# First raw Bass version of a fused attention-plus-MoE block: hand-written semaphores on five engines, expert work interleaved with the next token block's attention rounds

A Trainium2 kernel in raw Bass, reviewed for correctness before it was run.

## The reference

~~~python
import numpy as np
import jax
import jax.numpy as jnp
def _softmax(x, axis=-1):
    return jax.nn.softmax(x, axis=axis)
def _gelu(x):
    return jax.nn.gelu(x, approximate=True)
def _silu(x):
    return jax.nn.silu(x)
def _sigmoid(x):
    return jax.nn.sigmoid(x)
def _layernorm(x, axis=-1, eps=1e-05):
    m = jnp.mean(x, axis=axis, keepdims=True)
    v = jnp.var(x, axis=axis, keepdims=True)
    return (x - m) / jnp.sqrt(v + eps)
def _scatter_add(tgt, idx, src, axis=0):
    return tgt.at[idx].add(src)
def _segment_sum(src, seg, n):
    return jax.ops.segment_sum(src, seg, n)
kernel_name = 'mk_sandwich_d1_jaxref_r8_2fe901'
def setup_inputs(seed: int=0):
    np.random.seed(seed)
    _w = jnp.asarray
    def _L0_attn_setup():
        import jax, jax.numpy as jnp
        import numpy as np
        DIM = 128
        HEADS = 16
        HEAD_DIM = DIM // HEADS
        THRESH = 0.29514
        SHARP = 15.0
        LN_EPS = 1e-05
        NORM_EPS = 1e-12
        def _l2norm(t):
            n = jnp.sqrt(jnp.sum(t * t, axis=-1, keepdims=True))
            return t / jnp.maximum(n, NORM_EPS)
        key = jax.random.key(seed)
        ks = jax.random.split(key, 8)
        s = 1.0 / np.sqrt(DIM)
        sg = 1.0 / np.sqrt(HEAD_DIM)
        return {'x': jax.random.normal(ks[0], (2, 256, DIM), dtype=jnp.float32), 'Wq': jax.random.uniform(ks[1], (DIM, DIM), jnp.float32, -s, s), 'Wk': jax.random.uniform(ks[2], (DIM, DIM), jnp.float32, -s, s), 'Wv': jax.random.uniform(ks[3], (DIM, DIM), jnp.float32, -s, s), 'gq': jax.random.uniform(ks[4], (HEAD_DIM,), jnp.float32, -sg, sg), 'gk': jax.random.uniform(ks[5], (HEAD_DIM,), jnp.float32, -sg, sg), 'Wo': jax.random.uniform(ks[6], (DIM, DIM), jnp.float32, -s, s), 'bo': jax.random.uniform(ks[7], (DIM,), jnp.float32, -s, s), 'ln_w': jnp.ones((DIM,), jnp.float32), 'ln_b': jnp.zeros((DIM,), jnp.float32)}
    _L0_attn_in = _L0_attn_setup()
    def _L0_ffn_setup():
        import jax, jax.numpy as jnp
        import numpy as np
        B, S, D, F, E, K = (4, 256, 128, 512, 8, 2)
        FS = 128
        LN_EPS = 1e-05
        def _swiglu(x, gu_w, dn_w):
            gate, up = jnp.split(x @ gu_w, 2, axis=-1)
            gate = jnp.clip(gate, -10.0, 10.0)
            return jax.nn.silu(gate) * up @ dn_w
        key = jax.random.key(seed)
        ks = jax.random.split(key, 6)
        s = 0.02
        return {'x': jax.random.normal(ks[0], (B, S, D), jnp.float32), 'ln_gamma': jnp.ones((D,), jnp.float32), 'ln_beta': jnp.zeros((D,), jnp.float32), 'router_w': jax.random.normal(ks[1], (D, E), jnp.float32) * s, 'gate_up_w': jax.random.normal(ks[2], (E, D, 2 * F), jnp.float32) * s, 'down_w': jax.random.normal(ks[3], (E, F, D), jnp.float32) * s, 'shared_gate_up_w': jax.random.normal(ks[4], (D, 2 * FS), jnp.float32) * s, 'shared_down_w': jax.random.normal(ks[5], (FS, D), jnp.float32) * s}
    _L0_ffn_in = _L0_ffn_setup()
    _d = {'L0_attn_x': _L0_attn_in['x'], 'L0_attn_Wq': _L0_attn_in['Wq'], 'L0_attn_Wk': _L0_attn_in['Wk'], 'L0_attn_Wv': _L0_attn_in['Wv'], 'L0_attn_gq': _L0_attn_in['gq'], 'L0_attn_gk': _L0_attn_in['gk'], 'L0_attn_Wo': _L0_attn_in['Wo'], 'L0_attn_bo': _L0_attn_in['bo'], 'L0_attn_ln_w': _L0_attn_in['ln_w'], 'L0_attn_ln_b': _L0_attn_in['ln_b'], 'L0_ffn_ln_gamma': _L0_ffn_in['ln_gamma'], 'L0_ffn_ln_beta': _L0_ffn_in['ln_beta'], 'L0_ffn_router_w': _L0_ffn_in['router_w'], 'L0_ffn_gate_up_w': _L0_ffn_in['gate_up_w'], 'L0_ffn_down_w': _L0_ffn_in['down_w'], 'L0_ffn_shared_gate_up_w': _L0_ffn_in['shared_gate_up_w'], 'L0_ffn_shared_down_w': _L0_ffn_in['shared_down_w']}
    _x0 = _d['L0_attn_x']
    _d['L0_attn_x'] = jax.random.normal(jax.random.fold_in(jax.random.key(seed), 1), (1, 2048, 128), dtype=_x0.dtype)
    del _x0
    return _d
def reference(L0_attn_x, L0_attn_Wq, L0_attn_Wk, L0_attn_Wv, L0_attn_gq, L0_attn_gk, L0_attn_Wo, L0_attn_bo, L0_attn_ln_w, L0_attn_ln_b, L0_ffn_ln_gamma, L0_ffn_ln_beta, L0_ffn_router_w, L0_ffn_gate_up_w, L0_ffn_down_w, L0_ffn_shared_gate_up_w, L0_ffn_shared_down_w):
    def _L0_attn_ref(x, Wq, Wk, Wv, gq, gk, Wo, bo, ln_w, ln_b):
        import jax, jax.numpy as jnp
        import numpy as np
        DIM = 128
        HEADS = 16
        HEAD_DIM = DIM // HEADS
        THRESH = 0.29514
        SHARP = 15.0
        LN_EPS = 1e-05
        NORM_EPS = 1e-12
        def _l2norm(t):
            n = jnp.sqrt(jnp.sum(t * t, axis=-1, keepdims=True))
            return t / jnp.maximum(n, NORM_EPS)
        B, T, D = x.shape
        mu = jnp.mean(x, axis=-1, keepdims=True)
        var = jnp.mean((x - mu) ** 2, axis=-1, keepdims=True)
        x_norm = (x - mu) / jnp.sqrt(var + LN_EPS) * ln_w + ln_b
        def split_heads(t):
            return t.reshape(B, T, HEADS, HEAD_DIM).transpose(0, 2, 1, 3)
        q = _l2norm(split_heads(x_norm @ Wq))
        k = _l2norm(split_heads(x_norm @ Wk))
        v = split_heads(x @ Wv)
        align = jnp.einsum('bhtd,bhsd->bhts', q, k)
        resonance = jax.nn.sigmoid((align - THRESH) * SHARP)
        gate_q = jnp.einsum('bhtd,d->bht', q, gq)
        gate_k = jnp.einsum('bhsd,d->bhs', k, gk)
        modulation = resonance * gate_q[..., :, None] * gate_k[..., None, :]
        collapse = jnp.einsum('bhts,bhsd->bhtd', modulation, v)
        collapse = collapse.transpose(0, 2, 1, 3).reshape(B, T, D)
        return collapse @ Wo + bo
    def _L0_ffn_ref(x, ln_gamma, ln_beta, router_w, gate_up_w, down_w, shared_gate_up_w, shared_down_w):
        import jax, jax.numpy as jnp
        import numpy as np
        B, S, D, F, E, K = (4, 256, 128, 512, 8, 2)
        FS = 128
        LN_EPS = 1e-05
        def _swiglu(x, gu_w, dn_w):
            gate, up = jnp.split(x @ gu_w, 2, axis=-1)
            gate = jnp.clip(gate, -10.0, 10.0)
            return jax.nn.silu(gate) * up @ dn_w
        b, s, d = x.shape
        xf = x.reshape(-1, d)
        mu = jnp.mean(xf, axis=-1, keepdims=True)
        var = jnp.var(xf, axis=-1, keepdims=True)
        xn = (xf - mu) * jax.lax.rsqrt(var + LN_EPS) * ln_gamma + ln_beta
        logits = xn @ router_w
        probs = jax.nn.softmax(logits, axis=-1)
        topv, topi = jax.lax.top_k(probs, K)
        topv = topv / jnp.sum(topv, axis=-1, keepdims=True)
        comb = jnp.sum(jax.nn.one_hot(topi, E, dtype=xn.dtype) * topv[..., None], axis=1)
        out = jnp.zeros_like(xf)
        for e in range(E):
            out = out + comb[:, e:e + 1] * _swiglu(xn, gate_up_w[e], down_w[e])
        out = out + _swiglu(xn, shared_gate_up_w, shared_down_w)
        return out.reshape(b, s, d)
    x = L0_attn_x
    x = x + _layernorm(_L0_attn_ref(_layernorm(x, axis=-1), L0_attn_Wq, L0_attn_Wk, L0_attn_Wv, L0_attn_gq, L0_attn_gk, L0_attn_Wo, L0_attn_bo, L0_attn_ln_w, L0_attn_ln_b), axis=-1)
    x = x + _layernorm(_L0_ffn_ref(_layernorm(x, axis=-1), L0_ffn_ln_gamma, L0_ffn_ln_beta, L0_ffn_router_w, L0_ffn_gate_up_w, L0_ffn_down_w, L0_ffn_shared_gate_up_w, L0_ffn_shared_down_w), axis=-1)
    return x
_drawn_inputs = setup_inputs
def setup_inputs(seed=0):
    import zlib
    import numpy as np
    out = dict(_drawn_inputs(seed))
    spreads = {'L0_attn_ln_w': (1.0, 0.2),
     'L0_attn_ln_b': (0.0, 0.1),
     'L0_ffn_ln_gamma': (1.0, 0.2),
     'L0_ffn_ln_beta': (0.0, 0.1)}
    factors = {}
    for name, (base, spread) in spreads.items():
        noise = np.random.default_rng([zlib.crc32(name.encode()), seed]).standard_normal(out[name].shape)
        drawn = base * np.exp(spread * noise) if base else spread * noise
        out[name] = jnp.asarray(drawn.astype(out[name].dtype))
    for name, factor in factors.items():
        out[name] = (out[name] * factor).astype(out[name].dtype)
    return out
~~~

## The kernel

A first version; none has passed the check yet.

The kernel runs sigmoid attention and a top-2 mixture of eight experts plus a shared expert over 2048 tokens, in four blocks of 512. A prologue builds normalised q and k as fp16 hi/lo pairs. Then 64 score/value rounds per block run on the PE while projection, routing and 33 expert chunks of the previous block are slotted between rounds. Every engine has its own instruction stream, and monotonic semaphores, each incremented by one producer, order the streams. The gate/up weights are split into two float32r parts and multiplied in three passes to keep accuracy.

~~~python
from contextlib import ExitStack
import concourse.bass as bass
from concourse import mybir
P = 128
T = 2048
D = 128
H = 16
HD = D // H
SLOTS = 4
G = 4
NG = H // G
TB = 512
SUB = TB // P
NB = T // TB
ST = T // P
E = 8
F = 512
FC = F // P
NCH = E * FC + 1
GU = E * 2 * F + 2 * P
ROUNDS = NG * ST
SPL = 1024
NSPL = -(-GU // SPL)
THRESH, SHARP, EPS, NORM_EPS = 0.29514, 15.0, 1e-5, 1e-12
QK_SCALE = 64.0
RSQRT_MAGIC = 1597463007.0
F32 = mybir.dt.float32
F32R = mybir.dt.float32r
F16 = mybir.dt.float16
BF16 = mybir.dt.bfloat16
I32 = mybir.dt.int32
U32 = mybir.dt.uint32
ALU = mybir.AluOpType
ACT = mybir.ActivationFunctionType
AX_X = mybir.AxisListType.X
C_ID, C_MA, C_MB, C_IO = 0, P, 2 * P, 3 * P
V_LNW, V_LNB, V_GAM, V_BET, V_GQ, V_GK, V_BO = 0, 1, 2, 3, 4, 5, 5 + HD
NCONST, NVEC = 3 * P + E, 5 + HD + D
PRO_STEPS = 53
BLK_STEPS = 105
def chunk_round(c):
    return 7 + int(c * 1.6)
def build(nc, x, wqkv, vecs, consts, ident16, wo, router, gu, down, out):
    ctx = ExitStack()
    with ctx:
        def sb(name, shape, dt=F32):
            return ctx.enter_context(nc.sbuf_tensor(name, shape, dt))
        def sem(name):
            return ctx.enter_context(nc.semaphore(name))
        x_sb = sb("x_sb", [P, ST, D])
        const_sb = sb("const_sb", [P, NCONST])
        vec_sb = sb("vec_sb", [P, NVEC])
        id16 = sb("id16", [P, P], F16)
        w_qkv = sb("w_qkv", [P, 3 * D])
        wo_sb = sb("wo_sb", [P, NG, D])
        rw_sb = sb("rw_sb", [P, E])
        lnb_all = sb("lnb_all", [P, P])
        b_qk = sb("b_qk", [P, 2 * D])
        gu_hi = sb("gu_hi", [P, GU], F32R)
        gu_lo = sb("gu_lo", [P, GU], F32R)
        down_sb = sb("down_sb", [P, NCH, D])
        vg = sb("vg", [P, ST, H, HD])
        kT = sb("kT", [P, NG, T], F16)
        qT = sb("qT", [P, NG, TB], F16)
        q_pad = sb("q_pad", [P, NG, G, TB], F16)
        res = sb("res", [P, 2, G, TB])
        coll = sb("coll", [P, NG, TB])
        gate_q = sb("gate_q", [P, TB])
        gq_parts = sb("gq_parts", [P, 8])
        gq16 = sb("gq16", [P, 3], BF16)
        gm_a = sb("gm_a", [P, P], BF16)
        gm_b = sb("gm_b", [P, P], BF16)
        gm_t = sb("gm_t", [P, P])
        sig_bias = sb("sig_bias", [P, 1])
        tok = sb("tok", [P, SUB, D])
        xn_hi = sb("xn_hi", [P, TB], F32R)
        xn_lo = sb("xn_lo", [P, TB], F32R)
        comb_all = sb("comb_all", [P, 2, TB])
        bst = sb("bst", [P, SUB, 6])
        mv = sb("mv", [P, SUB, 2])
        small = sb("small", [P, 8, SUB])
        logit = sb("logit", [P, SUB, E])
        top = sb("top", [P, SUB, 8])
        topi = sb("topi", [P, SUB, 8], U32)
        topf = sb("topf", [P, SUB, 2])
        tdiff = sb("tdiff", [P, SUB])
        twt = sb("twt", [P, 2, SUB])
        hot = sb("hot", [P, 3, SUB, E])
        work = sb("work", [P, 12 * TB])
        gate_c = [work[:, n * TB:(n + 1) * TB] for n in (0, 1)]
        prod = [work[:, n * TB:(n + 1) * TB] for n in (2, 3)]
        sg = [work[:, n * TB:(n + 1) * TB] for n in (4, 5)]
        hid = [work[:, n * TB:(n + 1) * TB] for n in (6, 7)]
        x1 = work[:, 8 * TB:9 * TB].rearrange("p (s d) -> p s d", s=SUB)
        acc = work[:, 9 * TB:10 * TB]
        tmp = work[:, 10 * TB:11 * TB]
        xnT = work[:, 11 * TB:12 * TB]
        combT = tmp[0:E, :]
        raw_w = [work[:, n * SPL:(n + 1) * SPL] for n in (0, 1)]
        hT = work[:, 0:TB]
        raw = work[:, TB:4 * TB].rearrange("p (s n) -> p s n", s=SUB)
        qk = work[:, 4 * TB:6 * TB].rearrange("p (w n) -> p w n", w=2)
        sq = work[:, 6 * TB:8 * TB].rearrange("p (n d) -> p n d", d=HD)
        split = work[:, 8 * TB:12 * TB].bitcast(F16).rearrange(
            "p (w n s d) -> p w n s d", w=2, s=SLOTS, d=HD)
        ssq = sb("ssq", [P, 2, SUB * H])
        rn = sb("rn", [P, 2 * SUB * H])
        rn_t = sb("rn_t", [P, 2 * SUB * H])
        gk_s = sb("gk_s", [P, SUB * H])
        q_dram = nc.dram_tensor("q_dram", (NB, P, NG, TB), F16).ap()
        comb_dram = nc.dram_tensor("comb_dram", (E, TB), F32).ap()
        S = ctx.enter_context(nc.psum_tensor("S", [P, G, TB], F32))
        AV = ctx.enter_context(nc.psum_tensor("AV", [P, TB], F32))
        GB = ctx.enter_context(nc.psum_tensor("GB", [P, TB], F32))
        UB = ctx.enter_context(nc.psum_tensor("UB", [P, TB], F32))
        OB = ctx.enter_context(nc.psum_tensor("OB", [P, TB], F32))
        ident = const_sb[:, C_ID:C_ID + P]
        iota = const_sb[:, C_IO:C_IO + E]
        def col(n):
            return vec_sb[:, n:n + 1]
        in_x = sem("in_x")
        in_w = sem("in_w")
        in_down = sem("in_down")
        in_raw = sem("in_raw")
        zeroed = sem("zeroed")
        setup = sem("setup")
        bias_mm = sem("bias_mm")
        pro = sem("pro")
        h_ready = sem("h_ready")
        hT_mm = sem("hT_mm")
        hT_ready = sem("hT_ready")
        qkv_mm = sem("qkv_mm")
        raw_ready = sem("raw_ready")
        qk_ready = sem("qk_ready")
        sq_ready = sem("sq_ready")
        unit_ready = sem("unit_ready")
        hi_ready = sem("hi_ready")
        lo_ready = sem("lo_ready")
        vg_ready = sem("vg_ready")
        qk_tr = sem("qk_tr")
        qk_copied = sem("qk_copied")
        q_saved = sem("q_saved")
        q_staged = sem("q_staged")
        w_hi = sem("w_hi")
        w_lo = sem("w_lo")
        score_mm = sem("score_mm")
        sig_done = sem("sig_done")
        av_mm = sem("av_mm")
        gateb_mm = sem("gateb_mm")
        gateb_copied = sem("gateb_copied")
        coll_ready = sem("coll_ready")
        proj_mm = sem("proj_mm")
        blk = sem("blk")
        n2_ready = sem("n2_ready")
        n2_mm = sem("n2_mm")
        xn_ready = sem("xn_ready")
        router_mm = sem("router_mm")
        diff_ready = sem("diff_ready")
        twt_ready = sem("twt_ready")
        comb_ready = sem("comb_ready")
        combT_mm = sem("combT_mm")
        combT_ready = sem("combT_ready")
        comb_saved = sem("comb_saved")
        comb_in = [sem("comb_in0"), sem("comb_in1")]
        gate_mm = sem("gate_mm")
        up_mm = sem("up_mm")
        gate_clipped = sem("gate_clipped")
        prod_ready = sem("prod_ready")
        sg_ready = sem("sg_ready")
        hid_ready = sem("hid_ready")
        down_mm = sem("down_mm")
        acc_ready = sem("acc_ready")
        fin_mm = sem("fin_mm")
        fin_read = sem("fin_read")
        out_ready = sem("out_ready")
        out_saved = sem("out_saved")
        def rsqrt(link, v, y, t):
            link(nc.vector.tensor_scalar(t.bitcast(I32), v.bitcast(I32), 1, None, ALU.logical_shift_right))
            link(nc.vector.tensor_scalar(y.bitcast(I32), t.bitcast(I32), -1.0, RSQRT_MAGIC, ALU.mult, ALU.add))
            for _ in range(3):
                link(nc.vector.scalar_tensor_tensor(out=t, in0=y, scalar=-0.5, in1=y, op0=ALU.mult, op1=ALU.mult))
                link(nc.vector.tensor_tensor(t, t, v, ALU.mult))
                link(nc.vector.scalar_tensor_tensor(out=y, in0=t, scalar=1.5, in1=y, op0=ALU.add, op1=ALU.mult))
        class Steps:
            def __init__(self, eng, s, base):
                self.eng, self.s, self.base, self.n = eng, s, base, 0
            def count(self, ins):
                self.n += 1
                ins.then_inc(self.s, 1)
            def __call__(self, ins):
                self.count(ins)
                self.eng.wait_ge(self.s, self.base + self.n)
        def after_wait(eng):
            eng.wait_ge(in_w, 6 * 16)
        def wait(eng, s, value):
            if not isinstance(value, int) or value > 0:
                eng.wait_ge(s, value)
        block = ctx.enter_context(nc.Block())
        @block.sync
        def _(sp):
            for j in range(NB):
                sp.dma_start(x_sb[:, j * SUB:(j + 1) * SUB, :], x[:, j * SUB:(j + 1) * SUB, :]).then_inc(in_x, 16)
            for dst, src in ((const_sb, consts), (vec_sb, vecs), (id16, ident16), (w_qkv, wqkv),
                             (wo_sb, wo), (rw_sb, router)):
                sp.dma_start(dst[:], src).then_inc(in_w, 16)
            sp.dma_start(down_sb[:], down).then_inc(in_down, 16)
            with sp.Fori(0, NB) as i:
                sp.wait_ge(qk_copied, i * 4 + 2)
                sp.dma_start(q_dram[bass.ds(i, 1)].rearrange("o p g t -> (o p) g t"), qT[:]).then_inc(q_saved, 16)
            sp.wait_ge(q_saved, 16 * NB)
            sp.wait_ge(qk_copied, 4 * NB)
            sp.wait_ge(vg_ready, NB)
            for n in range(NSPL):
                w = min(SPL, GU - n * SPL)
                if n >= 2:
                    sp.wait_ge(w_lo, n - 1)
                sp.dma_start(raw_w[n % 2][:, 0:w], gu[:, n * SPL:n * SPL + w]).then_inc(in_raw, 16)
            def experts(i):
                sp.wait_ge(combT_ready, i)
                sp.dma_start(comb_dram, combT).then_inc(comb_saved, 16)
                sp.wait_ge(comb_saved, i * 16)
                for e in range(E):
                    if e >= 2:
                        sp.wait_ge(acc_ready, (i - 1) * (E + 1) + e - 1)
                    sp.dma_start(comb_all[:, e % 2, :], comb_dram[e, :].partition_broadcast(P)).then_inc(comb_in[e % 2], 16)
                sp.wait_ge(out_ready, i)
                sp.dma_start(out[:, bass.ds((i - 1) * SUB, SUB), :], tok[:]).then_inc(out_saved, 16)
            with sp.Fori(1, NB) as i:
                experts(i)
            experts(NB)
            sp.wait_ge(out_saved, 16 * NB)
            sp.wait_ge(q_staged, (NB + 1) * NG * 5 * 16)
        @block.gpsimd
        def _(pool):
            nc.gpsimd.memset(q_pad[:].rearrange("p g j t -> p (g j t)").bitcast(F32), 0.0).then_inc(zeroed, 1)
            for n in range(NSPL):
                a, w = n * SPL, min(SPL, GU - n * SPL)
                pool.wait_ge(in_raw, 16 * (n + 1))
                nc.gpsimd.tensor_scalar(gu_hi[:, a:a + w], raw_w[n % 2][:, 0:w], 1.0, 0.0, ALU.mult, ALU.add).then_inc(w_hi, 1)
                pool.wait_ge(w_hi, n + 1)
                nc.gpsimd.tensor_tensor(gu_lo[:, a:a + w], raw_w[n % 2][:, 0:w], gu_hi[:, a:a + w].bitcast(F32),
                                        ALU.subtract).then_inc(w_lo, 1)
            def experts(i):
                for c in range(NCH):
                    n = (i - 1) * NCH + c
                    pool.wait_ge(prod_ready, n + 1)
                    pool.wait_ge(sg_ready, n + 1)
                    wait(pool, down_mm, n - 1 if c >= 2 or not isinstance(i, int) or i > 1 else 0) if c >= 2 else (
                        pool.wait_ge(down_mm, (i - 1) * NCH))
                    nc.gpsimd.tensor_tensor(hid[c % 2], prod[c % 2], sg[c % 2], ALU.mult).then_inc(hid_ready, 1)
            with pool.Fori(1, NB) as i:
                experts(i)
            experts(NB)
        @block.scalar
        def _(act):
            with act.Fori(0, NB) as i:
                act.wait_ge(hT_mm, i + 1)
                nc.scalar.activation(hT, UB[:], ACT.Copy).then_inc(hT_ready, 1)
                for j in range(SUB):
                    act.wait_ge(qkv_mm, i * SUB + j + 1)
                    nc.scalar.activation(raw[:, j, :], (GB, OB)[j % 2][:, 0:3 * D], ACT.Copy).then_inc(raw_ready, 1)
                act.wait_ge(qk_ready, i * SUB + SUB)
                nc.scalar.activation(sq, qk.rearrange("p w n -> p (w n)").rearrange("p (n d) -> p n d", d=HD),
                                     ACT.Square).then_inc(sq_ready, 1)
                act.wait_ge(unit_ready, i + 1)
                for w, slots in ((0, slice(0, 3, 2)), (1, slice(0, 2))):
                    for part in (0, 1):
                        s = slots.start + part * (slots.step or 1)
                        nc.scalar.activation(split[:, w, :, s, :], qk[:, w, :].rearrange("p (n d) -> p n d", d=HD),
                                             ACT.Copy).then_inc(hi_ready, 1)
                for b in range(4):
                    dst = qT[:] if b < 2 else kT[:, :, bass.ds(i * TB, TB)]
                    g = 2 * (b % 2)
                    if b == 0:
                        act.wait_ge(q_saved, i * 16)
                    act.wait_ge(qk_tr, i * 4 + b + 1)
                    nc.scalar.activation(dst[:, g:g + 2, :], (UB, OB)[b % 2][:].bitcast(F16).rearrange("p (g t) -> p g t", g=2),
                                         ACT.Copy).then_inc(qk_copied, 1)
            act.wait_ge(q_saved, 16 * NB)
            act.wait_ge(zeroed, 1)
            def stage(b, g):
                src = q_dram[bass.ds(b, 1)].rearrange("o p g t -> (o p) g t") if not isinstance(b, int) else q_dram[b]
                for j in range(G):
                    r = slice(32 * j, 32 * j + 32)
                    act.dma_start(q_pad[r, g, j, :], src[r, g, :]).then_inc(q_staged, 16)
                act.dma_start(qT[:, g, :], src[:, g, :]).then_inc(q_staged, 16)
            for g in range(NG):
                stage(0, g)
            def silu(i, c):
                n = (i - 1) * NCH + c
                act.wait_ge(gate_clipped, n + 1)
                if c >= 2:
                    act.wait_ge(hid_ready, n - 1)
                nc.scalar.activation(sg[c % 2], gate_c[c % 2], ACT.Sigmoid).then_inc(sg_ready, 1)
            def top_weights(i):
                act.wait_ge(diff_ready, i)
                nc.scalar.activation(twt[:, 0, :], tdiff[:], ACT.Sigmoid, scale=-1.0).then_inc(twt_ready, 1)
                nc.scalar.activation(twt[:, 1, :], tdiff[:], ACT.Sigmoid).then_inc(twt_ready, 1)
            def rounds(i, experts):
                for k in range(ROUNDS):
                    for half in (0, 1):
                        act.wait_ge(score_mm, i * 2 * ROUNDS + 2 * k + half + 1)
                        if half == 0:
                            wait(act, av_mm, i * ROUNDS + k - 1)
                        nc.scalar.activation(
                            res[:, k % 2, 2 * half:2 * half + 2, :].rearrange("p h t -> p (h t)"),
                            S[:, 2 * half:2 * half + 2, :].rearrange("p h t -> p (h t)"), ACT.Sigmoid,
                            bias=sig_bias[:, 0:1], scale=SHARP / (QK_SCALE * QK_SCALE)).then_inc(sig_done, 1)
                    g, s = k // ST, k % ST
                    if s == 10:
                        act.wait_ge(gateb_mm, i * NG + g + 1)
                        wait(act, coll_ready, i * NG + g)
                        nc.scalar.activation(gate_q[:], GB[:], ACT.Copy, scale=1.0 / QK_SCALE).then_inc(gateb_copied, 1)
                    if s == 1 and g > 0:
                        act.wait_ge(score_mm, i * 2 * ROUNDS + 2 * g * ST)
                        act.wait_ge(gateb_mm, i * NG + g)
                        stage((i + 1) % NB, g - 1)
                    if experts:
                        if k == 7:
                            top_weights(i)
                        for c in range(NCH):
                            if chunk_round(c) == k:
                                silu(i, c)
                act.wait_ge(gateb_mm, i * NG + NG)
                stage((i + 1) % NB, NG - 1)
            act.wait_ge(setup, 1)
            rounds(0, False)
            with act.Fori(1, NB) as i:
                rounds(i, True)
            top_weights(NB)
            for c in range(NCH):
                silu(NB, c)
        @block.tensor
        def _(pe):
            pe.wait_ge(in_w, 6 * 16)
            pe.wait_ge(setup, 3)
            nc.tensor.matmul(GB[:, 0:2 * D], lnb_all[:], w_qkv[:, 0:2 * D], start=True, stop=True).then_inc(bias_mm, 1)
            pe.wait_ge(setup, 5)
            with pe.Fori(0, NB) as i:
                pe.wait_ge(h_ready, i * SUB + SUB)
                pe.wait_ge(qk_copied, i * 4)
                for j in range(SUB):
                    mm = nc.tensor.transpose(UB[:, j * P:(j + 1) * P], tok[:, j, :], ident)
                mm.then_inc(hT_mm, 1)
                pe.wait_ge(hT_ready, i + 1)
                for j in range(SUB):
                    if j >= 2:
                        pe.wait_ge(raw_ready, i * SUB + j - 1)
                    nc.tensor.matmul((GB, OB)[j % 2][:, 0:3 * D], hT[:, j * P:(j + 1) * P], w_qkv[:],
                                     start=True, stop=True).then_inc(qkv_mm, 1)
                pe.wait_ge(raw_ready, i * SUB + SUB)
                pe.wait_ge(hi_ready, i * 4 + 4)
                for b in range(4):
                    pe.wait_ge(lo_ready, i * 2 + b // 2 + 1)
                    if b >= 2:
                        pe.wait_ge(qk_copied, i * 4 + b - 1)
                    bank = (UB, OB)[b % 2][:].bitcast(F16)
                    for gg in (0, 1):
                        for j in range(SUB):
                            n = j * H + (2 * (b % 2) + gg) * G
                            mm = nc.tensor.transpose(
                                bank[:, gg * TB + j * P:gg * TB + (j + 1) * P],
                                split[:, b // 2, n:n + G, :, :].rearrange("p n s d -> p (n s d)"), id16[:])
                    mm.then_inc(qk_tr, 1)
            pe.wait_ge(qk_copied, 4 * NB)
            pe.wait_ge(vg_ready, NB)
            pe.wait_ge(in_down, 16)
            def scores(i, k):
                g, s = k // ST, k % ST
                if s == 0:
                    pe.wait_ge(q_staged, (i * NG + g + 1) * 5 * 16)
                for j in range(G):
                    if j % 2 == 0:
                        wait(pe, sig_done, i * 2 * ROUNDS + 2 * k + j // 2 - 1)
                    mm = nc.tensor.matmul(S[:, j, :], kT[:, g, s * P:(s + 1) * P], q_pad[:, g, j, :], start=True, stop=True)
                    if j % 2 == 1:
                        mm.then_inc(score_mm, 1)
            def values(i, k):
                g, s = k // ST, k % ST
                if s == 0:
                    wait(pe, coll_ready, i * NG + g)
                for j in range(G):
                    if j % 2 == 0:
                        pe.wait_ge(sig_done, i * 2 * ROUNDS + 2 * k + j // 2 + 1)
                    mm = nc.tensor.matmul(AV[32 * j:32 * j + HD, :], vg[:, s, G * g + j, :], res[:, k % 2, j, :],
                                          start=s == 0, stop=s == ST - 1)
                mm.then_inc(av_mm, 1)
            def gate_rows(i, g, before):
                pe.wait_ge(*before)
                nc.tensor.matmul(GB[:], gm_a[:], qT[:, g, :], start=True, stop=False)
                nc.tensor.matmul(GB[:], gm_b[:], qT[:, g, :], start=False, stop=True).then_inc(gateb_mm, 1)
            def project(i):
                pe.wait_ge(coll_ready, i * NG)
                pe.wait_ge(gateb_copied, i * NG)
                for j in range(SUB):
                    for g in range(NG):
                        mm = nc.tensor.matmul(GB[:, j * D:(j + 1) * D], coll[:, g, j * P:(j + 1) * P], wo_sb[:, g, :],
                                              start=g == 0, stop=g == NG - 1)
                mm.then_inc(proj_mm, 1)
            def turn_tokens(i):
                pe.wait_ge(n2_ready, i)
                for j in range(SUB):
                    mm = nc.tensor.transpose(UB[:, j * P:(j + 1) * P], tok[:, j, :], ident)
                mm.then_inc(n2_mm, 1)
            def route(i):
                pe.wait_ge(xn_ready, i * 3)
                for j in range(SUB):
                    mm = nc.tensor.matmul(GB[:, j * E:(j + 1) * E], xnT[:, j * P:(j + 1) * P], rw_sb[:], start=True, stop=True)
                mm.then_inc(router_mm, 1)
            def turn_comb(i):
                pe.wait_ge(comb_ready, i)
                for j in range(SUB):
                    mm = nc.tensor.matmul(GB[0:E, j * P:(j + 1) * P], hot[:, 2, j, :], ident, start=True, stop=True)
                mm.then_inc(combT_mm, 1)
            def three_passes(bank, a):
                for n, (w, v) in enumerate(((gu_hi, xn_hi), (gu_hi, xn_lo), (gu_lo, xn_hi))):
                    mm = nc.tensor.matmul(bank[:], w[:, a:a + P], v[:], start=n == 0, stop=n == 2)
                return mm
            def gate_up(i, c, gate_reader):
                n = (i - 1) * NCH + c
                a, gap = (c // FC * 2 * F + c % FC * P, F) if c < E * FC else (E * 2 * F, P)
                pe.wait_ge(*gate_reader)
                three_passes(GB, a).then_inc(gate_mm, 1)
                if c >= 2:
                    hidden_out(i, c - 2)
                if c == 0:
                    pe.wait_ge(xn_ready, i * 3)
                else:
                    pe.wait_ge(prod_ready, n)
                three_passes(UB, a + gap).then_inc(up_mm, 1)
            def hidden_out(i, c):
                pe.wait_ge(hid_ready, (i - 1) * NCH + c + 1)
                if c % FC == 0:
                    pe.wait_ge(acc_ready, (i - 1) * (E + 1) + c // FC)
                nc.tensor.matmul(OB[:], down_sb[:, c, :], hid[c % 2], start=c % FC == 0,
                                 stop=c % FC == FC - 1 or c == NCH - 1).then_inc(down_mm, 1)
            def turn_out(i):
                pe.wait_ge(acc_ready, i * (E + 1))
                for j in range(SUB):
                    mm = nc.tensor.transpose(UB[:, j * P:(j + 1) * P], acc[:, j * P:(j + 1) * P], ident)
                mm.then_inc(fin_mm, 1)
            def extras(i, k, attention):
                g, s = k // ST, k % ST
                if k == 0:
                    project(i)
                if k == 4:
                    turn_tokens(i)
                if k == 5:
                    route(i)
                if k == 6:
                    turn_comb(i)
            def chunk_at(i, k, gate_reader):
                for c in range(NCH):
                    if chunk_round(c) == k:
                        gate_up(i, c, gate_reader)
                        return gate_clipped, (i - 1) * NCH + c + 1
                return gate_reader
            def rounds(i, experts):
                reader = (gateb_copied, i * NG) if experts else (qk_copied, 4 * NB)
                for k in range(ROUNDS):
                    scores(i, k)
                    if experts:
                        extras(i, k, True)
                        if k == 6:
                            reader = (combT_ready, i)
                        reader = chunk_at(i, k, reader)
                        if k == chunk_round(NCH - 1) + 1:
                            hidden_out(i, NCH - 2)
                        if k == chunk_round(NCH - 1) + 2:
                            hidden_out(i, NCH - 1)
                        if k == ROUNDS - 1:
                            turn_out(i)
                    if k % ST == 9:
                        gate_rows(i, k // ST, reader)
                        reader = (gateb_copied, i * NG + k // ST + 1)
                    if k > 0:
                        values(i, k - 1)
                values(i, ROUNDS - 1)
            pe.wait_ge(setup, 8)
            rounds(0, False)
            pe.wait_ge(w_lo, NSPL)
            with pe.Fori(1, NB) as i:
                rounds(i, True)
            project(NB)
            turn_tokens(NB)
            route(NB)
            turn_comb(NB)
            reader = (combT_ready, NB)
            for c in range(NCH):
                gate_up(NB, c, reader)
                reader = (gate_clipped, (NB - 1) * NCH + c + 1)
            hidden_out(NB, NCH - 2)
            hidden_out(NB, NCH - 1)
            turn_out(NB)
        @block.vector
        def _(dve):
            v = nc.vector
            v.memset(sig_bias[:], -SHARP * THRESH).then_inc(setup, 1)
            v.memset(AV[:], 0.0).then_inc(setup, 1)
            dve.wait_ge(in_w, 6 * 16)
            v.tensor_copy(lnb_all[:], col(V_LNB).to_broadcast([P, P])).then_inc(setup, 1)
            dve.wait_ge(bias_mm, 1)
            v.tensor_copy(b_qk[:], GB[:, 0:2 * D]).then_inc(setup, 1)
            v.tensor_scalar(w_qkv[:, 0:2 * D], w_qkv[:, 0:2 * D], col(V_LNW), None, ALU.mult).then_inc(setup, 1)
            v.tensor_copy(gq16[:, 0:1], col(V_GQ)).then_inc(setup, 1)
            dve.wait_ge(setup, 6)
            setup_n = Steps(dve, pro, 0)
            setup_n(v.tensor_tensor(gq_parts[:, 0:1], col(V_GQ), gq16[:, 0:1], ALU.subtract))
            setup_n(v.tensor_copy(gq16[:, 1:2], gq_parts[:, 0:1]))
            setup_n(v.tensor_tensor(gq_parts[:, 1:2], gq_parts[:, 0:1], gq16[:, 1:2], ALU.subtract))
            setup_n(v.tensor_copy(gq16[:, 2:3], gq_parts[:, 1:2]))
            setup_n(v.tensor_copy(gq_parts[:, 2:5], gq16[:, 0:3]))
            setup_n(v.tensor_scalar(gm_t[:], const_sb[:, C_MA:C_MA + P], gq_parts[:, 2:3], None, ALU.mult))
            v.scalar_tensor_tensor(out=gm_a[:], in0=const_sb[:, C_MB:C_MB + P], scalar=gq_parts[:, 3:4], in1=gm_t[:],
                                   op0=ALU.mult, op1=ALU.add).then_inc(setup, 1)
            v.tensor_scalar(gm_b[:], const_sb[:, C_MA:C_MA + P], gq_parts[:, 4:5], None, ALU.mult).then_inc(setup, 1)
            SETUP = setup_n.n
            dve.wait_ge(in_x, 16 * NB)
            s_var, s_r1, s_r2, s_t, s_v2 = (small[:, n, :] for n in range(5))
            def stats(link, src):
                for j in range(SUB):
                    ins = v.bn_stats(bst[:, j, :], src(j))
                    if j < SUB - 1:
                        link.count(ins)
                    else:
                        link(ins)
                after_wait(dve)
                for j in range(SUB):
                    ins = v.bn_aggr(mv[:, j, :], bst[:, j, :])
                    if j < SUB - 1:
                        link.count(ins)
                    else:
                        link(ins)
            def twice(link):
                link(v.tensor_scalar(s_var, mv[:, :, 1], EPS, None, ALU.add))
                rsqrt(link, s_var, s_r1, s_t)
                link(v.tensor_tensor(s_t, s_r1, s_r1, ALU.mult))
                link(v.tensor_tensor(s_v2, s_t, mv[:, :, 1], ALU.mult))
                link(v.tensor_scalar(s_v2, s_v2, EPS, None, ALU.add))
                rsqrt(link, s_v2, s_r2, s_t)
            with dve.Fori(0, NB) as i:
                link = Steps(dve, pro, i * PRO_STEPS + SETUP)
                stats(link, lambda j: x_sb[:, bass.ds(i * SUB + j, 1), :].rearrange("p o d -> p (o d)"))
                twice(link)
                dve.wait_ge(hT_mm, i)
                for j in range(SUB):
                    v.tensor_scalar(tok[:, j, :], x_sb[:, bass.ds(i * SUB + j, 1), :].rearrange("p o d -> p (o d)"),
                                    mv[:, j, 0:1], s_r1[:, j:j + 1], ALU.subtract, ALU.mult).then_inc(h_ready, 1)
                for j in range(SUB):
                    dve.wait_ge(raw_ready, i * SUB + j + 1)
                    if j == 0:
                        dve.wait_ge(hi_ready, i * 4)
                    v.scalar_tensor_tensor(
                        out=qk[:, :, j * D:(j + 1) * D], in0=raw[:, j, 0:2 * D].rearrange("p (w n) -> p w n", w=2),
                        scalar=s_r2[:, j:j + 1], in1=b_qk[:].rearrange("p (w n) -> p w n", w=2),
                        op0=ALU.mult, op1=ALU.add).then_inc(qk_ready, 1)
                dve.wait_ge(qk_ready, i * SUB + SUB)
                dve.wait_ge(sq_ready, i + 1)
                ss = ssq[:].rearrange("p w n -> p (w n)")
                link(v.tensor_reduce(ss, sq, AX_X, ALU.add))
                link(v.tensor_scalar(ss, ss, NORM_EPS * NORM_EPS, None, ALU.max))
                rsqrt(link, ss, rn[:], rn_t[:])
                link(v.tensor_scalar(rn[:], rn[:], QK_SCALE, None, ALU.mult))
                both = qk.rearrange("p w n -> p (w n)").rearrange("p (n d) -> p n d", d=HD)
                v.tensor_tensor(both, both, rn[:].unsqueeze(2).to_broadcast([P, 2 * SUB * H, HD]), ALU.mult).then_inc(unit_ready, 1)
                dve.wait_ge(unit_ready, i + 1)
                unit_k = qk[:, 1, :].rearrange("p (n d) -> p n d", d=HD)
                unit_q = qk[:, 0, :].rearrange("p (n d) -> p n d", d=HD)
                gk = vec_sb[:, V_GK:V_GK + HD].unsqueeze(1).to_broadcast([P, SUB * H, HD])
                link(v.tensor_tensor(sq[:, 0:SUB * H, :], unit_k, gk, ALU.mult))
                link(v.tensor_reduce(gk_s[:], sq[:, 0:SUB * H, :], AX_X, ALU.add))
                link(v.tensor_scalar(gk_s[:], gk_s[:], 1.0 / QK_SCALE, None, ALU.mult))
                v.tensor_tensor(vg[:, bass.ds(i * SUB, SUB), :, :],
                                raw[:, :, 2 * D:3 * D].rearrange("p s (h d) -> p s h d", d=HD),
                                gk_s[:].rearrange("p (s h) -> p s h", s=SUB).unsqueeze(3).to_broadcast([P, SUB, H, HD]),
                                ALU.mult).then_inc(vg_ready, 1)
                dve.wait_ge(hi_ready, i * 4 + 4)
                for w, unit, los in ((0, unit_q, (1, 3)), (1, unit_k, (2, 3))):
                    link(v.tensor_tensor(split[:, w, :, los[0], :], unit, split[:, w, :, 0, :], ALU.subtract))
                    v.tensor_copy(split[:, w, :, los[1], :], split[:, w, :, los[0], :]).then_inc(lo_ready, 1)
                assert link.n == PRO_STEPS, link.n
            def collapse(i, g):
                dve.wait_ge(av_mm, i * ROUNDS + (g + 1) * ST)
                dve.wait_ge(gateb_copied, i * NG + g + 1)
                if g == 0:
                    wait(dve, proj_mm, i)
                v.tensor_tensor(coll[:, g, :], AV[:], gate_q[:], ALU.mult).then_inc(coll_ready, 1)
            def attention_out(i, link):
                wait(dve, out_saved, (i - 1) * 16)
                dve.wait_ge(proj_mm, i)
                bo = vec_sb[:, V_BO:V_BO + D].unsqueeze(1).to_broadcast([P, SUB, D])
                link(v.tensor_tensor(tok[:], GB[:].rearrange("p (s d) -> p s d", s=SUB), bo, ALU.add))
                stats(link, lambda j: tok[:, j, :])
                link(v.tensor_scalar(s_var, mv[:, :, 1], EPS, None, ALU.add))
                rsqrt(link, s_var, s_r1, s_t)
                for j in range(SUB):
                    link(v.tensor_scalar(tok[:, j, :], tok[:, j, :], mv[:, j, 0:1], s_r1[:, j:j + 1], ALU.subtract, ALU.mult))
                link(v.tensor_tensor(x1, tok[:], x_sb[:, bass.ds((i - 1) * SUB, SUB), :], ALU.add))
                stats(link, lambda j: x1[:, j, :])
                twice(link)
                link(v.tensor_tensor(s_r1, s_r1, s_r2, ALU.mult))
                for j in range(SUB):
                    ins = v.tensor_scalar(tok[:, j, :], x1[:, j, :], mv[:, j, 0:1], s_r1[:, j:j + 1], ALU.subtract, ALU.mult)
                    if j < SUB - 1:
                        link(ins)
                    else:
                        ins.then_inc(n2_ready, 1)
            def expert_in(i):
                dve.wait_ge(n2_mm, i)
                v.tensor_scalar(xnT, UB[:], col(V_GAM), col(V_BET), ALU.mult, ALU.add).then_inc(xn_ready, 1)
                dve.wait_ge(xn_ready, i * 3 - 2)
                v.tensor_copy(xn_hi[:], xnT).then_inc(xn_ready, 1)
                dve.wait_ge(xn_ready, i * 3 - 1)
                v.tensor_tensor(xn_lo[:], xnT, xn_hi[:].bitcast(F32), ALU.subtract).then_inc(xn_ready, 1)
            def choose(i, link):
                dve.wait_ge(router_mm, i)
                link(v.tensor_copy(logit[:], GB[:, 0:SUB * E].rearrange("p (s e) -> p s e", s=SUB)))
                after_wait(dve)
                for j in range(SUB):
                    ins = v.max(top[:, j, :], logit[:, j, :])
                    if j < SUB - 1:
                        link.count(ins)
                    else:
                        link(ins)
                v.tensor_tensor(tdiff[:], top[:, :, 1], top[:, :, 0], ALU.subtract).then_inc(diff_ready, 1)
                for j in range(SUB):
                    ins = v.max_index(topi[:, j, :], top[:, j, :], logit[:, j, :])
                    if j < SUB - 1:
                        link.count(ins)
                    else:
                        link(ins)
                link(v.tensor_copy(topf[:], topi[:, :, 0:2]))
                for n in (0, 1):
                    link(v.tensor_tensor(hot[:, n], iota.unsqueeze(1).to_broadcast([P, SUB, E]),
                                         topf[:, :, n:n + 1].to_broadcast([P, SUB, E]), ALU.is_equal))
            def combine(i, link):
                dve.wait_ge(twt_ready, i * 2)
                for n in (0, 1):
                    link(v.tensor_tensor(hot[:, n], hot[:, n], twt[:, n, :].unsqueeze(2).to_broadcast([P, SUB, E]), ALU.mult))
                v.tensor_tensor(hot[:, 2], hot[:, 0], hot[:, 1], ALU.add).then_inc(comb_ready, 1)
                dve.wait_ge(combT_mm, i)
                v.tensor_copy(combT, GB[0:E, :]).then_inc(combT_ready, 1)
            def hidden(i, c):
                n = (i - 1) * NCH + c
                dve.wait_ge(gate_mm, n + 1)
                if c >= 2:
                    dve.wait_ge(sg_ready, n - 1)
                v.tensor_scalar(gate_c[c % 2], GB[:], 10.0, -10.0, ALU.min, ALU.max).then_inc(gate_clipped, 1)
                dve.wait_ge(up_mm, n + 1)
                dve.wait_ge(gate_clipped, n + 1)
                if c >= 2:
                    dve.wait_ge(hid_ready, n - 1)
                v.tensor_tensor(prod[c % 2], gate_c[c % 2], UB[:], ALU.mult).then_inc(prod_ready, 1)
            def add_expert(i, e, link):
                n = (i - 1) * (E + 1)
                dve.wait_ge(down_mm, (i - 1) * NCH + min((e + 1) * FC, NCH))
                if e < E:
                    dve.wait_ge(comb_in[e % 2], ((i - 1) * (E // 2) + e // 2 + 1) * 16)
                if e == 0:
                    v.tensor_tensor(acc, OB[:], comb_all[:, 0, :], ALU.mult).then_inc(acc_ready, 1)
                elif e < E:
                    link(v.tensor_tensor(tmp, OB[:], comb_all[:, e % 2, :], ALU.mult))
                    dve.wait_ge(acc_ready, n + e)
                    v.tensor_tensor(acc, acc, tmp, ALU.add).then_inc(acc_ready, 1)
                else:
                    dve.wait_ge(acc_ready, n + e)
                    v.tensor_tensor(acc, acc, OB[:], ALU.add).then_inc(acc_ready, 1)
            def finish(i, link):
                dve.wait_ge(fin_mm, i)
                stats(link, lambda j: UB[:, j * P:(j + 1) * P])
                link(v.tensor_scalar(s_var, mv[:, :, 1], EPS, None, ALU.add))
                rsqrt(link, s_var, s_r1, s_t)
                for j in range(SUB):
                    v.tensor_scalar(tok[:, j, :], UB[:, j * P:(j + 1) * P], mv[:, j, 0:1], s_r1[:, j:j + 1],
                                    ALU.subtract, ALU.mult).then_inc(fin_read, 1)
                dve.wait_ge(fin_read, i * SUB)
                v.tensor_tensor(tok[:], tok[:], x1, ALU.add).then_inc(out_ready, 1)
            def rounds(i, experts):
                link = Steps(dve, blk, (i - 1) * BLK_STEPS) if experts else None
                for k in range(ROUNDS):
                    if experts:
                        if k == 0:
                            attention_out(i, link)
                        if k == 5:
                            expert_in(i)
                        if k == 6:
                            choose(i, link)
                            combine(i, link)
                        for c in range(NCH):
                            if chunk_round(c) == k:
                                hidden(i, c)
                                if c >= 5 and c % FC == 1:
                                    add_expert(i, c // FC - 1, link)
                        if k == chunk_round(NCH - 1) + 1:
                            add_expert(i, E - 1, link)
                        if k == chunk_round(NCH - 1) + 2:
                            add_expert(i, E, link)
                    if k % ST == 0 and k > 0:
                        collapse(i, k // ST - 1)
                collapse(i, NG - 1)
                if experts:
                    finish(i, link)
                    assert link.n == BLK_STEPS, link.n
            rounds(0, False)
            with dve.Fori(1, NB) as i:
                rounds(i, True)
            link = Steps(dve, blk, (NB - 1) * BLK_STEPS)
            attention_out(NB, link)
            expert_in(NB)
            choose(NB, link)
            combine(NB, link)
            for c in range(NCH):
                hidden(NB, c)
                if c >= 5 and c % FC == 1:
                    add_expert(NB, c // FC - 1, link)
            add_expert(NB, E - 1, link)
            add_expert(NB, E, link)
            finish(NB, link)
def _layout(inputs):
    import numpy as np
    a = {k[3:]: np.asarray(v) for k, v in inputs.items()}
    f = np.float32
    rows = np.arange(P)
    same_head = rows[:, None] // 32 == rows[None, :] // 32
    first = (rows[:, None] % 32) < 16
    consts = np.concatenate([np.eye(P), same_head & first, same_head & ~first,
                             np.broadcast_to(np.arange(E), (P, E))], axis=1).astype(f)
    gq = np.tile(a["attn_gq"], P // HD)[:, None]
    gk = np.broadcast_to(a["attn_gk"], (P, HD))
    bo = np.broadcast_to(a["attn_bo"], (P, D))
    vecs = np.concatenate([a["attn_ln_w"][:, None], a["attn_ln_b"][:, None], a["ffn_ln_gamma"][:, None],
                           a["ffn_ln_beta"][:, None], gq, gk, bo], axis=1)
    wo = np.zeros((G, 32, NG, D), f)
    wo[:, :HD] = a["attn_Wo"].reshape(NG, G, HD, D).transpose(1, 2, 0, 3)
    gu = np.concatenate([a["ffn_gate_up_w"].transpose(1, 0, 2).reshape(D, E * 2 * F), a["ffn_shared_gate_up_w"]], axis=1)
    down = np.concatenate([a["ffn_down_w"].reshape(E * FC, P, D), a["ffn_shared_down_w"][None]]).transpose(1, 0, 2)
    return {
        "x": a["attn_x"].reshape(ST, P, D).transpose(1, 0, 2),
        "wqkv": np.concatenate([a["attn_Wq"], a["attn_Wk"], a["attn_Wv"]], axis=1),
        "vecs": vecs, "consts": consts, "ident16": np.eye(P, dtype=np.float16),
        "wo": wo.reshape(P, NG, D), "router": a["ffn_router_w"], "gu": gu, "down": down,
    }
def kernel(**inputs):
    import numpy as _np
    import concourse.bacc as _bacc
    from concourse import mybir as _mybir
    from concourse.bass_utils import run_bass_kernel_spmd as _run
    nc = _bacc.Bacc("TRN2", target_bir_lowering=False, num_devices=1)
    arrays, args = {}, []
    for name, a in _layout(inputs).items():
        a = _np.ascontiguousarray(a)
        arrays[f"in_{name}"] = a
        args.append(nc.dram_tensor(f"in_{name}", a.shape, _mybir.dt.from_np(a.dtype), kind="ExternalInput").ap())
    args.append(nc.dram_tensor("out_0", (P, ST, D), _mybir.dt.float32, kind="ExternalOutput").ap())
    build(nc, *args)
    r = _run(nc, [arrays], core_ids=[0])
    got = r.results[0]["out_0"]
    return got.transpose(1, 0, 2).reshape(1, T, D)
~~~

## The check

The check is the build for the chip, then a run in the instruction-level simulator with its race detector on. The run must end, and the outputs must be finite and agree with the reference within bounds. The ways it can end:

A. it passes
B. a data race: two accesses to the same memory (SBUF, PSUM or DRAM) that nothing orders, a PSUM bank conflict among them
C. a semaphore race: a wait that different increments can meet, or an increment or clear that is not ordered with a wait and can change what the wait sees
D. deadlock or hang: instructions wait on each other for ever, whether the build finds the cycle, the simulator stops, or the run times out
E. NaN or inf turns up in an output or on the way
F. wrong values: finite, but they differ from the reference by more than the check allows
G. a read of memory that was never written or still holds another tile's data, or an access out of bounds
H. the build refuses the kernel: no space, an operand or instruction that the hardware rules do not allow, or a check of the builder such as low-precision accumulation
I. the chip stops the program with an error

## The review, before the run

**Space.** The SBUF tensors sum to about 210,700 bytes per partition. The Trainium skill's SBUF page gives about 208 KiB (212,992 bytes) usable, so they fit narrowly. PSUM is S (4 banks) plus AV, GB, UB and OB, exactly 8. There are 57 semaphores.

**Step counts.**
- Prologue: 8 + 26 + 14 + 3 + 2 = 53, which matches `PRO_STEPS`.
- Block: 64 (attention_out) + 12 + 2 + 7 + 20 = 105, which matches `BLK_STEPS`.

**Prologue.**
- `tok` is guarded by `hT_mm`, `qk` by `hi_ready`, `qT` by `q_saved`, and `split` by ACT's earlier `qk_tr` waits.
- UB and OB reuse is covered by `raw_ready` and `qk_copied`.
- `raw_w` overlays `hT` and `raw`; SP waits for `vg_ready` and `qk_copied` first. No cycle was found.

**Attention rounds.**
- S is guarded by `sig_done` 2k-1 and 2k, and `res` by `av_mm` k-1.
- AV is guarded by `coll_ready`, and `gate_q` by `coll_ready` i*NG+g.
- The AV rows the matmuls never write are zeroed by the memset.
- Restaging `q_pad` and `qT` waits for that group's scores and gate rows. The `q_staged` total of 1600 matches 100 DMAs.

**Expert buffers.** `gate_c`, `prod`, `sg` and `hid` are each gated two chunks back. `GB` passes along the `reader` chain; the gate rounds 9, 25, 41 and 57 hold no chunk.

**Numerics.** The hi/lo slots give all four q·k products, and 64·64 is undone in the sigmoid scale. The top-2 weights as sigmoid(±difference) equal the renormalised softmax. The double layernorm folds correctly.

**DMA semaphores.** `in_raw` has two loads in flight, and `pool.wait_ge(in_raw, 16 * (n + 1))` separates them by count only. The first four `stage(0, g)` calls put 20 DMAs on `q_staged` while PE waits for 80. The Trainium skill's DMA page says such a wait can be met by the later DMA's increments. `comb_in` is split by slot, but these two are not. Whether the detector treats one queue's DMAs as ordered is not settled by anything shown.

**Least trusted place: the routing hand-off in rounds 6 and 7.** For i = 1 the streams run as follows.

- PE, k = 6: `scores(i, k)` raises `score_mm` to 128 + 14 = 142. Then `extras` calls `turn_comb(i)`, which does `pe.wait_ge(comb_ready, i)`. `scores(i, 7)` lies behind it in the same stream.
- DVE, k = 6: `choose(i, link)` raises `diff_ready`. Then `combine(i, link)` does `dve.wait_ge(twt_ready, i * 2)`, that is 2, before it can raise `comb_ready`.
- ACT: `twt_ready` comes only from `top_weights(i)`, called under `if k == 7:`. That sits after the round's two sigmoids, the first of which needs `act.wait_ge(score_mm, i * 2 * ROUNDS + 2 * k + half + 1)` = 128 + 14 + 0 + 1 = 143.

PE holds 143 back until `comb_ready`. DVE holds `comb_ready` back until `twt_ready`. ACT holds `twt_ready` back until 143. Block 0 calls `rounds(0, False)` without `top_weights`, so `twt_ready` is still 0. No other instruction increments any of the three, and each engine's stream is in order, so the three wait for ever.

The tail would not show this, because there `top_weights(NB)` follows no score wait. Calling `top_weights` in ACT's round 6 removes the cycle: ACT then needs only `score_mm` 142, which PE raises before `turn_comb`. Moving `turn_comb` after the scores of round 7 would also break it.

The earlier hand-offs in the block (`project`, `turn_tokens`, `route`) involve only PE and DVE once block 0 is finished, and they complete.

**Remaining build risks.** These are bf16 weights against an fp16 moving operand in `gate_rows`, fp32 matmuls with output at partition 96, and `(i + 1) % NB` on a loop register.

Chances: A 1%, B 3%, C 16%, D 71%, E 1%, F 1%, G 1%, H 6%, I 0%.

Forecast: D

## The result

The version failed with a semaphore race.

~~~text
SemaphoreRace: Pool (I-174) waits for semaphore $103 in_raw >= 16, which can be met by SP (I-83) (incremented it to 16) and also by SP (I-84) (incremented it to 32): on hardware the wait may pass after either.
~~~

## The repair

A later version passed the same check. Against the failing version:

~~~diff
--- before.py
+++ after.py
@@ -38,8 +38,10 @@
 NCONST, NVEC = 3 * P + E, 5 + HD + D
 PRO_STEPS = 53
 BLK_STEPS = 105
+COMB_CHUNK = 1
 def chunk_round(c):
     return 7 + int(c * 1.6)
+COMB_ROUND = chunk_round(COMB_CHUNK)
 def build(nc, x, wqkv, vecs, consts, ident16, wo, router, gu, down, out):
     ctx = ExitStack()
     with ctx:
@@ -83,6 +85,7 @@
         top = sb("top", [P, SUB, 8])
         topi = sb("topi", [P, SUB, 8], U32)
         topf = sb("topf", [P, SUB, 2])
+        pause = sb("pause", [P, 1])
         tdiff = sb("tdiff", [P, SUB])
         twt = sb("twt", [P, 2, SUB])
         hot = sb("hot", [P, 3, SUB, E])
@@ -121,7 +124,7 @@
         in_x = sem("in_x")
         in_w = sem("in_w")
         in_down = sem("in_down")
-        in_raw = sem("in_raw")
+        in_raw = [sem("in_raw0"), sem("in_raw1")]
         zeroed = sem("zeroed")
         setup = sem("setup")
         bias_mm = sem("bias_mm")
@@ -140,7 +143,7 @@
         qk_tr = sem("qk_tr")
         qk_copied = sem("qk_copied")
         q_saved = sem("q_saved")
-        q_staged = sem("q_staged")
+        q_staged = [sem(f"q_staged{g}") for g in range(NG)]
         w_hi = sem("w_hi")
         w_lo = sem("w_lo")
         score_mm = sem("score_mm")
@@ -187,11 +190,11 @@
             def count(self, ins):
                 self.n += 1
                 ins.then_inc(self.s, 1)
-            def __call__(self, ins):
+            def __call__(self, ins, alone=False):
                 self.count(ins)
                 self.eng.wait_ge(self.s, self.base + self.n)
-        def after_wait(eng):
-            eng.wait_ge(in_w, 6 * 16)
+                if alone:
+                    self.eng.memset(pause[:], 0.0)
         def wait(eng, s, value):
             if not isinstance(value, int) or value > 0:
                 eng.wait_ge(s, value)
@@ -214,7 +217,7 @@
                 w = min(SPL, GU - n * SPL)
                 if n >= 2:
                     sp.wait_ge(w_lo, n - 1)
-                sp.dma_start(raw_w[n % 2][:, 0:w], gu[:, n * SPL:n * SPL + w]).then_inc(in_raw, 16)
+                sp.dma_start(raw_w[n % 2][:, 0:w], gu[:, n * SPL:n * SPL + w]).then_inc(in_raw[n % 2], 16)
             def experts(i):
                 sp.wait_ge(combT_ready, i)
                 sp.dma_start(comb_dram, combT).then_inc(comb_saved, 16)
@@ -229,13 +232,14 @@
                 experts(i)
             experts(NB)
             sp.wait_ge(out_saved, 16 * NB)
-            sp.wait_ge(q_staged, (NB + 1) * NG * 5 * 16)
+            for g in range(NG):
+                sp.wait_ge(q_staged[g], (NB + 1) * 5 * 16)
         @block.gpsimd
         def _(pool):
             nc.gpsimd.memset(q_pad[:].rearrange("p g j t -> p (g j t)").bitcast(F32), 0.0).then_inc(zeroed, 1)
             for n in range(NSPL):
                 a, w = n * SPL, min(SPL, GU - n * SPL)
-                pool.wait_ge(in_raw, 16 * (n + 1))
+                pool.wait_ge(in_raw[n % 2], 16 * (n // 2 + 1))
                 nc.gpsimd.tensor_scalar(gu_hi[:, a:a + w], raw_w[n % 2][:, 0:w], 1.0, 0.0, ALU.mult, ALU.add).then_inc(w_hi, 1)
                 pool.wait_ge(w_hi, n + 1)
                 nc.gpsimd.tensor_tensor(gu_lo[:, a:a + w], raw_w[n % 2][:, 0:w], gu_hi[:, a:a + w].bitcast(F32),
@@ -282,8 +286,8 @@
                 src = q_dram[bass.ds(b, 1)].rearrange("o p g t -> (o p) g t") if not isinstance(b, int) else q_dram[b]
                 for j in range(G):
                     r = slice(32 * j, 32 * j + 32)
-                    act.dma_start(q_pad[r, g, j, :], src[r, g, :]).then_inc(q_staged, 16)
-                act.dma_start(qT[:, g, :], src[:, g, :]).then_inc(q_staged, 16)
+                    act.dma_start(q_pad[r, g, j, :], src[r, g, :]).then_inc(q_staged[g], 16)
+                act.dma_start(qT[:, g, :], src[:, g, :]).then_inc(q_staged[g], 16)
             for g in range(NG):
                 stage(0, g)
             def silu(i, c):
@@ -368,7 +372,7 @@
             def scores(i, k):
                 g, s = k // ST, k % ST
                 if s == 0:
-                    pe.wait_ge(q_staged, (i * NG + g + 1) * 5 * 16)
+                    pe.wait_ge(q_staged[g], (i + 1) * 5 * 16)
                 for j in range(G):
                     if j % 2 == 0:
                         wait(pe, sig_done, i * 2 * ROUNDS + 2 * k + j // 2 - 1)
@@ -407,8 +411,9 @@
                 for j in range(SUB):
                     mm = nc.tensor.matmul(GB[:, j * E:(j + 1) * E], xnT[:, j * P:(j + 1) * P], rw_sb[:], start=True, stop=True)
                 mm.then_inc(router_mm, 1)
-            def turn_comb(i):
+            def turn_comb(i, gate_reader):
                 pe.wait_ge(comb_ready, i)
+                pe.wait_ge(*gate_reader)
                 for j in range(SUB):
                     mm = nc.tensor.matmul(GB[0:E, j * P:(j + 1) * P], hot[:, 2, j, :], ident, start=True, stop=True)
                 mm.then_inc(combT_mm, 1)
@@ -447,8 +452,6 @@
                     turn_tokens(i)
                 if k == 5:
                     route(i)
-                if k == 6:
-                    turn_comb(i)
             def chunk_at(i, k, gate_reader):
                 for c in range(NCH):
                     if chunk_round(c) == k:
@@ -456,14 +459,15 @@
                         return gate_clipped, (i - 1) * NCH + c + 1
                 return gate_reader
             def rounds(i, experts):
-                reader = (gateb_copied, i * NG) if experts else (qk_copied, 4 * NB)
+                reader = (diff_ready, i) if experts else (qk_copied, 4 * NB)
                 for k in range(ROUNDS):
                     scores(i, k)
                     if experts:
                         extras(i, k, True)
-                        if k == 6:
+                        reader = chunk_at(i, k, reader)
+                        if k == COMB_ROUND:
+                            turn_comb(i, reader)
                             reader = (combT_ready, i)
-                        reader = chunk_at(i, k, reader)
                         if k == chunk_round(NCH - 1) + 1:
                             hidden_out(i, NCH - 2)
                         if k == chunk_round(NCH - 1) + 2:
@@ -484,11 +488,13 @@
             project(NB)
             turn_tokens(NB)
             route(NB)
-            turn_comb(NB)
-            reader = (combT_ready, NB)
+            reader = (diff_ready, NB)
             for c in range(NCH):
                 gate_up(NB, c, reader)
                 reader = (gate_clipped, (NB - 1) * NCH + c + 1)
+                if c == COMB_CHUNK:
+                    turn_comb(NB, reader)
+                    reader = (combT_ready, NB)
             hidden_out(NB, NCH - 2)
             hidden_out(NB, NCH - 1)
             turn_out(NB)
@@ -523,8 +529,7 @@
                     if j < SUB - 1:
                         link.count(ins)
                     else:
-                        link(ins)
-                after_wait(dve)
+                        link(ins, alone=True)
                 for j in range(SUB):
                     ins = v.bn_aggr(mv[:, j, :], bst[:, j, :])
                     if j < SUB - 1:
@@ -614,8 +619,7 @@
                 v.tensor_tensor(xn_lo[:], xnT, xn_hi[:].bitcast(F32), ALU.subtract).then_inc(xn_ready, 1)
             def choose(i, link):
                 dve.wait_ge(router_mm, i)
-                link(v.tensor_copy(logit[:], GB[:, 0:SUB * E].rearrange("p (s e) -> p s e", s=SUB)))
-                after_wait(dve)
+                link(v.tensor_copy(logit[:], GB[:, 0:SUB * E].rearrange("p (s e) -> p s e", s=SUB)), alone=True)
                 for j in range(SUB):
                     ins = v.max(top[:, j, :], logit[:, j, :])
                     if j < SUB - 1:
@@ -638,6 +642,7 @@
                 for n in (0, 1):
                     link(v.tensor_tensor(hot[:, n], hot[:, n], twt[:, n, :].unsqueeze(2).to_broadcast([P, SUB, E]), ALU.mult))
                 v.tensor_tensor(hot[:, 2], hot[:, 0], hot[:, 1], ALU.add).then_inc(comb_ready, 1)
+            def keep_comb(i):
                 dve.wait_ge(combT_mm, i)
                 v.tensor_copy(combT, GB[0:E, :]).then_inc(combT_ready, 1)
             def hidden(i, c):
@@ -689,6 +694,8 @@
                         for c in range(NCH):
                             if chunk_round(c) == k:
                                 hidden(i, c)
+                                if c == COMB_CHUNK:
+                                    keep_comb(i)
                                 if c >= 5 and c % FC == 1:
                                     add_expert(i, c // FC - 1, link)
                         if k == chunk_round(NCH - 1) + 1:
@@ -711,6 +718,8 @@
             combine(NB, link)
             for c in range(NCH):
                 hidden(NB, c)
+                if c == COMB_CHUNK:
+                    keep_comb(NB)
                 if c >= 5 and c % FC == 1:
                     add_expert(NB, c // FC - 1, link)
             add_expert(NB, E - 1, link)
~~~

## Why

**The fault.** The weight split streams nine slices (`GU` = 8448, `SPL` = 1024, so `NSPL` = 9) through two buffers, `raw_w[0]` and `raw_w[1]`. All nine loads count on one semaphore. SP runs

`sp.dma_start(raw_w[n % 2][:, 0:w], gu[:, n * SPL:n * SPL + w]).then_inc(in_raw, 16)`

and holds back only under `if n >= 2:`, with `sp.wait_ge(w_lo, n - 1)`. The loads for n = 0 and n = 1 therefore go out with nothing between them. Pool reads slice 0 after `pool.wait_ge(in_raw, 16 * (n + 1))`, which at n = 0 is `in_raw >= 16`.

The tool's message matches this count. I-83 is the first increment of `in_raw`, to 16, so it is the load for n = 0. I-84 is the second, to 32, so it is the load for n = 1. The value 16 is a sum, and increments of the second load can fill it before slice 0 has landed.

The pattern continues after the first pair. Load 2 needs only `w_lo >= 1`, which Pool raises before it waits for 32 on slice 1, so loads 1 and 2 can be in flight together.

**What removes it.** Two semaphores, `in_raw[n % 2]`, and the wait `pool.wait_ge(in_raw[n % 2], 16 * (n // 2 + 1))`. Load n + 2 uses the same semaphore as load n. It is issued only after `w_lo` reaches n + 1, which Pool raises after passing its wait for slice n. At most one load per semaphore is in flight, so each threshold has one possible source. This is a cure, because the wait now proves that its own slice has landed.

**The same fault elsewhere.** The first four `stage(0, g)` calls put 20 DMAs (320 counts) on one `q_staged`, while PE waits for 80 before group 0's scores. The repair gives each group its own semaphore and waits for `(i + 1) * 5 * 16`. A group is restaged only after its scores and gate rows, so the threshold is the full total of everything issued on that semaphore. The message does not name `q_staged`; whether the old form would have been reported in its turn is not run.

**A second fault that the repair also touches.** In block 1, PE's order is `scores(i, 6)`, which brings `score_mm` to 142, then `turn_comb`, which waits for `comb_ready`, then `scores(i, 7)`. DVE's `combine` waits for `twt_ready` before it raises `comb_ready`. ACT's `top_weights` stands in round 7 behind a wait for `score_mm >= 143`. By the code, PE waits for DVE, DVE for ACT, and ACT for PE.

The repair moves `turn_comb` to `COMB_ROUND` = 7 + int(1.6) = 8, after round 7's scores, and moves DVE's copy into `keep_comb`. The changed `reader` values and `turn_comb`'s new `gate_reader` wait keep GB ordered around that move. No run shows the old order hanging.

That cycle lies later than the race. `pe.wait_ge(w_lo, NSPL)` stands before `with pe.Fori(1, NB) as i:`, and `w_lo` needs Pool to have passed every `in_raw` wait.

**Unrelated.** Replacing `after_wait` with the `pause` memset changes DVE's own stream and adds one small SBUF tensor; it has no bearing on the message.

**Not settled.** No run tests the `in_raw` change alone. By reading, and unless the `q_staged` wait were reported first, block 1 would then stop in the cycle above. The need for the `pause` memset is also not shown.

## On a chip

Yes, it can do harm: Pool could pass the wait while some partitions of `raw_w[0]` still hold old prologue data, and `gu_hi` and `gu_lo` could carry wrong expert weights with no error raised. By reading, this version would then stop in the cycle above before PE used them. This rests on the Trainium skill's DMA page, which reports stale partitions on trn2 when two DMAs in flight shared one semaphore; this kernel was not run on a chip.

## The review in hindsight

The review found the failing line. It named `in_raw` with two loads in flight, quoted Pool's wait and cited the page that describes the hazard, yet it gave C 16% and forecast D. The step that went wrong is the weight given to "Whether the detector treats one queue's DMAs as ordered is not settled by anything shown." The DMA page it cited says that completion is not FIFO per issuing engine and that DMAs on one queue are not ordered. That gave good reason to expect a race detector to object.

It also did not compare when the two faults occur. `pe.wait_ge(w_lo, NSPL)` comes before PE's expert loop, so Pool must pass its `in_raw` waits before round 6 of block 1 can begin. The question was how the version fails first, and that line places the race ahead of the deadlock.

The deadlock trace itself agrees with the code, and the repair moves exactly that hand-off, though no run shows the hang.

## What to carry to other kernels

In hand-synchronised double buffering, count how many DMAs can be in flight on each semaphore at the moment of each wait. If a later DMA can be issued before the earlier one has landed, a threshold meant for the earlier one does not prove that the earlier one has landed. Use one semaphore per slot and check that the slot's next DMA is held back until the wait has passed, or wait for the total of everything that can have been issued on that semaphore by then. Sharing an issuing queue does not order the completions. When two faults are found, follow the waits between engines to see which must be reached first.
